# A change to a kernel

A Trainium2 kernel in raw Bass. Each change is traced through the code before it is run; then its result is given, and at the end why.

## The inputs

The reference program's inputs, by name, type and shape:

~~~text
L0_attn_x: float32 [4, 512, 128]
L0_attn_qkv_w: float32 [384, 128]
L0_attn_qkv_b: float32 [384]
L0_attn_proj_w: float32 [128, 128]
L0_attn_proj_b: float32 [128]
L0_ffn_w_gate: int32 [384, 128]
L0_ffn_w_up: int32 [384, 128]
L0_ffn_w_down: int32 [128, 384]
L1_attn_Wq: float32 [128, 128]
L1_attn_bq: float32 [128]
L1_attn_Wk: float32 [128, 128]
L1_attn_bk: float32 [128]
L1_attn_Wv: float32 [128, 128]
L1_attn_bv: float32 [128]
L1_attn_Wo: float32 [128, 128]
L1_attn_bo: float32 [128]
L1_attn_src_blocks: int32 [3]
L1_attn_tgt_blocks: int32 [3]
L1_ffn_gate_w: float32 [8, 128]
L1_ffn_gate_proj_w: float32 [8, 256, 128]
L1_ffn_up_proj_w: float32 [8, 256, 128]
L1_ffn_down_proj_w: float32 [8, 128, 256]
~~~

## The kernel

This version passes the check below. Parts that the changes do not touch are left out, as marked.

~~~python
from contextlib import ExitStack
import concourse.bass as bass
from concourse import mybir
F32 = mybir.dt.float32
BF16 = mybir.dt.bfloat16
I32 = mybir.dt.int32
ALU = mybir.AluOpType
ACT = mybir.ActivationFunctionType
AX_X = mybir.AxisListType.X
P = 128
EPS = 1e-5
MASKED = -1e30
def build(nc, x, qkv_wT, qkv_b, proj_wT, proj_b, wg_T, wu_T, wd_T, Wq_T, bq, Wk_T, bk, Wv_T, bv, Wo_T, bo,
          src_blocks, tgt_blocks, router_T, eg_T, eu_T, ed_T, out):
    B, S, D = x.shape
    H, HD = 16, 8
    NT = S // P
    G = 4
    STEPS = H // G
    HID = wg_T.shape[1]
    HB = HID // P
    E, EH = eg_T.shape[1], eg_T.shape[2]
    EB = EH // P
    T = B * S
    CAP = int(1.25 * T / E)
    NB = S // 64
    SLOT = 64
    ROWS = 96
    M_ROW, MASK_ROW = 48, 64
    QSCALE = HD ** -0.5
    NSRC = src_blocks.shape[0]
    x_mid = nc.dram_tensor("x_mid", (B, S, D), F32, kind="Internal").ap()
    v_bounce = nc.dram_tensor("v_bounce", (S, D), F32, kind="Internal").ap()
    with ExitStack() as ctx:
        def sb(name, shape, dt=F32):
            return ctx.enter_context(nc.sbuf_tensor(name, shape, dt))
        def sem(name):
            return ctx.enter_context(nc.semaphore(name))
# ... lines 39 to 85 left out
        QO = sb("QO", [ROWS, H, S], BF16)
        KO = sb("KO", [ROWS, H, S], BF16)
        Vp = sb("Vp", [P, NT, H, 32])
        PT = sb("PT", [P, 4, 2, S])
# ... lines 90 to 109 left out
        ps = ctx.enter_context(nc.psum_tensor("ps", [P, 8, 512], F32))
        def ps_bf(bank):
            return ps[:, bank, :].bitcast(BF16)
        MX_BANK, PV_BANK, SIDE_BANK = 4, 6, 7
        ROUTER_BANK, FIRST_MX_BANK = 3, 6
        K_BANK = 0
        LOGIT_BANK = 5
# ... lines 117 to 140 left out
        N_LOAD = 16 * len(loads)
        N_FIRST = 16 * len(first_loads)
        def first_setup_sync(sp):
            for dst, src in first_loads:
                sp.dma_start(dst, src).then_inc(first_loaded, 16)
        def setup_sync(sp):
            for dst, src in loads:
                sp.dma_start(dst, src).then_inc(loaded, 16)
        def first_setup_pool(pool):
            pool.memset(zero_b[:], 0.0).then_inc(zeros, 1)
            pool.memset(eps_t[:], EPS).then_inc(zeros, 1)
            pool.memset(neg_half[:], -0.5).then_inc(zeros, 1)
            pool.wait_ge(zeros, N_ZERO)
            for n, t in enumerate((ident, ident_bf)):
                pool.memset(t[:], 0.0).then_inc(consts, 1)
                pool.wait_ge(consts, 2 * n + 1)
                pool.affine_select(out=t[:], in_=t[:], compare_op=ALU.not_equal, fill=1.0, base=0,
                                   pattern=[[-1, P]], channel_multiplier=1).then_inc(consts, 1)
# ... lines 159 to 189 left out
        N_ZERO, N_IDENT, N_CONST, N_CLEARED = 3, 4, 14, 6
        def scale_q(eng, layer):
            eng.tensor_scalar(w_qkv[layer][:, 0:D], w_qkv[layer][:, 0:D], QSCALE, None, ALU.mult)
            return eng.tensor_scalar(b_qkv[layer][:, 0:D], b_qkv[layer][:, 0:D], QSCALE, None, ALU.mult)
        def first_setup_vector(dve):
            dve.wait_ge(first_loaded, N_FIRST)
            scale_q(dve, 0).then_inc(first_ready, 1)
            dve.wait_ge(first_ready, 1)
            dve.memset(KO[64:96], 0.0).then_inc(operands_cleared, 1)
        def setup_scalar(act):
            act.wait_ge(zeros, N_ZERO)
            act.copy(QO[64:96], zero_b[64:96].unsqueeze(2).to_broadcast([32, H, S])).then_inc(operands_cleared, 1)
        def setup_vector(dve):
            n = [0]
            def link(ins):
                n[0] += 1
                ins.then_inc(dve_setup, 1)
                dve.wait_ge(dve_setup, n[0])
# ... lines 208 to 229 left out
        def dequantize(pool):
            pool.wait_ge(loaded, N_LOAD)
            for n_w, (i, f) in enumerate(((wg_i, wg), (wu_i, wu), (wd_i, wd))):
                pool.tensor_copy(f[:], i[:]).then_inc(pool_setup, 1)
                pool.wait_ge(pool_setup, n_w + 1)
                pool.tensor_scalar(f[:], f[:], 1.0 / 127.0, None, ALU.mult)
            scale_q(pool, 1).then_inc(ready, 1)
# ... lines 237 to 290 left out
        EXPS = 2 * NT
        M_DMAS = 3
        V_DMAS = 16 * NT * STEPS
        MAXES = NT * G
        def head(s, g):
            return G * s + g
        def max_bank(s, i):
            return (FIRST_MX_BANK if s < 2 else MX_BANK) + i % 2
        def qkv_bank(n, t):
            return t if n is FIRST else SIDE_BANK
        def operand_bank(n, side, j):
            if j < 2:
                return MX_BANK + side
            return K_BANK if side == 1 and n.beside == 0 else ROUTER_BANK
        def turned_max_bank(s):
            return ROUTER_BANK if s == 0 else SIDE_BANK
        def gate_ups(L):
            return HB if L == 0 else E * EB
        def gate_up_weights(L, n):
            if L == 0:
                return wg[:, n * P:(n + 1) * P], wu[:, n * P:(n + 1) * P]
            e, i = n // EB, n % EB
            return eg[:, e, i * P:(i + 1) * P], eu[:, e, i * P:(i + 1) * P]
        def gu_bank(m):
            return m % 3
        class Unit:
            def __init__(self, L, b, beside=None):
                self.L, self.b, self.u = L, b, B * L + b
                self.beside = L if beside is None else beside
        FIRST = Unit(0, 0)
        def load_x(sp, n):
            if n.L == 1:
                sp.wait_ge(stored, 16 * n.b + 32)
            src = (x if n.L == 0 else x_mid)[n.b]
            sp.dma_start(x_next[:], src.rearrange("(t p) d -> p t d", p=P)).then_inc(x_loaded, 16)
        def max_rows_in(sp, w, s):
            sp.wait_ge(mT_ready, STEPS * w.u + s + 1)
            for i in range(3):
                sp.dma_start(QO[M_ROW + i:M_ROW + i + 1, G * s:G * s + G, :],
                             mT[G * i:G * i + G, s % 2, :]).then_inc(m_rows, 16)
        def place_values_1(sp, n):
            sp.wait_ge(pv_done, NT * STEPS * n.u)
            sp.wait_ge(qkv_read, NT * n.u + NT)
            sp.dma_start(v_bounce.rearrange("(t p) d -> p t d", p=P), v_nat[:]).then_inc(v_stored, 16)
            sp.wait_ge(v_stored, 16 * n.b + 16)
            v_pos = v_bounce.rearrange("(h k t) (c d) -> k (t c) h d", h=H, k=NT, c=H)
            for k in range(NT):
                for s in range(STEPS):
                    heads, c = slice(G * s, G * s + G), s % 2
                    sp.dma_start(Vp[:, k, heads, HD * c:HD * c + HD], v_pos[k][:, heads, :]).then_inc(v_loaded, 16)
        def store_x(sp, w):
            sp.wait_ge(unit_done, w.u + 2)
            dst = (x_mid if w.L == 0 else out)[w.b]
            sp.dma_start(dst.rearrange("(t p) d -> p t d", p=P), x_out[:]).then_inc(stored, 16)
        def sync_unit(sp, w, n):
            if n is not None:
                sp.wait_ge(x_taken, 2 * w.u + 2)
                load_x(sp, n)
            for s in range(1, STEPS):
                max_rows_in(sp, w, s)
            if n is not None and n.L == 1:
                place_values_1(sp, n)
            if n is not None:
                max_rows_in(sp, n, 0)
            store_x(sp, w)
        def reciprocal_deviation(pool, n):
            pool.wait_ge(mv_ready, n.u + 1)
            pool.tensor_tensor(var_eps[:], mv[:, :, 1], eps_t[:], ALU.add).then_inc(rstd_ready, 1)
            pool.wait_ge(rstd_ready, 2 * n.u + 1)
            pool.tensor_tensor(rstd[:], var_eps[:], neg_half[:], ALU.pow).then_inc(rstd_ready, 1)
        def take_x(pool, w):
            pool.wait_ge(unit_done, w.u + 1)
            pool.tensor_tensor(pool_taker[:, 0], eps_t[:], eps_t[:], ALU.add)
            pool.tensor_tensor(x_in[:], x_next[:], b_proj[w.L][:].unsqueeze(1).to_broadcast([P, NT, D]),
                               ALU.add).then_inc(x_taken, 1)
            pool.tensor_copy(xnT[:], xnT_next[:]).then_inc(x_taken, 1)
        def fill_slots(pool, n):
            pool.wait_ge(p3_ready, n.u + 1)
            pool.tensor_tensor(pool_taker[:, 1], eps_t[:], eps_t[:], ALU.add)
            slot_copy(pool, n, 2, 0).then_inc(R_ready, 1)
        def place_values_0(pool, n):
            if n is not FIRST:
                pool.wait_ge(pv_done, NT * STEPS * n.u)
                pool.tensor_tensor(pool_taker[:, 4], eps_t[:], eps_t[:], ALU.add)
            for c in range(2):
                src = v_nat[:].rearrange("p t (a c g d) -> p c (t a) g d", a=2, c=2, g=G)[:, c]
                dst = Vp[:].rearrange("p t (a c g) f -> p c (t a) g f", c=2, g=G)[:, c, :, :, HD * c:HD * c + HD]
                pool.tensor_copy(dst, src).then_inc(v_placed, 1)
        def pool_unit(pool, w, n):
            take_x(pool, w)
            if n is not None:
                reciprocal_deviation(pool, n)
                fill_slots(pool, n)
                if n.L == 0:
                    place_values_0(pool, n)
        def xnT_mms(pe, n):
            pe.wait_ge(xn_ready, n.u + 1)
            for t in range(NT):
                last = pe.transpose(ps[:, SIDE_BANK, t * P:(t + 1) * P], xn[:, t, :], ident[:])
            last.then_inc(xnT_ps, 1)
        def qkv_mm(pe, n, t):
            if t == 0:
                pe.wait_ge(xnT_ready, n.u + 1)
            elif n is not FIRST:
                pe.wait_ge(qkv_read, NT * n.u + t)
            pe.matmul(ps[:, qkv_bank(n, t), 0:3 * D], xnT_next[:, t * P:(t + 1) * P], w_qkv[n.L][:],
                      start=True, stop=True).then_inc(qkv_ps, 1)
        def operand_transposes(pe, n, side, j):
            ps_done, copied, other, R = ((q_ps, q_copied, k_copied, Rq), (k_ps, k_copied, q_copied, Rk))[side]
            bank = operand_bank(n, side, j)
            if (side, j) == (0, 0):
                pe.wait_ge(R1_ready, 5 * n.u + 5)
                pe.wait_ge(R_ready, n.u + 1)
            if j == 1 or (j == 3 and n.beside == 0):
                pe.wait_ge(copied, 8 * n.u + 2 * j)
            elif j >= 2 and (side, j) != (0, 2) and n.beside == 1:
                pe.wait_ge(other, 8 * n.u + (2 * j + 2 if side == 1 else 2 * j))
            Rv = R[:].rearrange("p (t h) s -> p t (h s)", t=NT)
            for i in range(2 * NT):
                t, c = (i % NT, G * j + 2 * (i // NT)) if n.L == 0 else (j, 2 * i)
                last = pe.transpose(ps_bf(bank)[:, i * P:(i + 1) * P], Rv[:, t, c * SLOT:(c + 2) * SLOT], ident_bf[:])
            last.then_inc(ps_done, 1)
        def max_mm(pe, w, s, i):
            qt, g = i // G, i % G
            if s == 0 and i == 0:
                if w.L == 1:
                    pe.wait_ge(rows_in, 16)
                pe.wait_ge(q_copied, 8 * w.u + 4)
                pe.wait_ge(k_copied, 8 * w.u + 4)
            if s == 2 and i == 0:
                pe.wait_ge(q_copied, 8 * w.u + 8)
                pe.wait_ge(k_copied, 8 * w.u + 8)
            if s > 0 or i >= 2:
                pe.wait_ge(max_read, MAXES * (STEPS * w.u + s) + i - 1)
            h = head(s, g)
            pe.matmul(ps[:, max_bank(s, i), :], QO[:, h, qt * P:(qt + 1) * P], KO[:, h, :],
                      start=True, stop=True).then_inc(max_ps, 1)
        def max_transposes(pe, w, s):
            pe.wait_ge(m_split, STEPS * w.u + s + 1)
            if s == 0:
                pe.wait_ge(k_copied, 8 * w.u + 8)
            for t in range(NT):
                last = pe.transpose(ps_bf(turned_max_bank(s))[0:3 * G, t * P:(t + 1) * P],
                                    mp[:, s % 2, t].rearrange("p i g -> p (i g)"), ident_bf[:])
            last.then_inc(mT_ps, 1)
        def score_mm(pe, w, s, k, g):
            i = 2 * k + g // 2
            if g % 2 == 0 and (s > 0 or i >= 2):
                pe.wait_ge(exp_done, EXPS * (STEPS * w.u + s) + i - 1)
            h = head(s, g)
            mm = pe.matmul(ps[:, 2 * (i % 2) + g % 2, :], KO[:, h, k * P:(k + 1) * P], QO[:, h, :],
                           start=True, stop=True)
            if g % 2 == 1:
                mm.then_inc(st_ps, 1)
        def value_mms(pe, w, s, k):
            pe.wait_ge(exp_done, EXPS * (STEPS * w.u + s) + 2 * k + 2)
            if s == 2 and k == 0:
                pe.wait_ge(o_copied, 2 * w.u + 1)
            if s == 0 and k == 0:
                if w.L == 0:
                    pe.wait_ge(v_placed, 2 * w.u + 2)
                else:
                    pe.wait_ge(v_loaded, V_DMAS * (w.b + 1))
            for g in range(G):
                last = pe.matmul(ps[32 * g:32 * g + 32, PV_BANK, :], Vp[:, k, head(s, g), :],
                                 PT[:, (2 * k + g // 2) % 4, g % 2, :],
                                 start=(s % 2 == 0 and k == 0), stop=(s % 2 == 1 and k == NT - 1))
            last.then_inc(pv_done, 1)
        def gate_up(pe, w, i, between=None):
            L, NG = w.L, gate_ups(w.L)
            for m, weight, done in ((2 * i, gate_up_weights(L, i)[0], gate_ps), (2 * i + 1, gate_up_weights(L, i)[1], up_ps)):
                before = m - 3
                if before >= 0:
                    pe.wait_ge((h_ready if before % 2 else silu_done)[L], NG * w.b + before // 2 + 1)
                pe.matmul(ps[:, gu_bank(m), :], weight, xnT[:], start=True, stop=True).then_inc(done[L], 1)
                if between is not None and m % 2 == 0:
                    between()
        def out_transposes(pe, w):
            for t in range(NT):
                for a in range(2):
                    c0 = ((t % 2) * 2 + a) * P
                    last = pe.transpose(ps[:, 4 + t // 2, c0:c0 + P], o_sb[:, a, t * P:(t + 1) * P], ident[:])
            last.then_inc(oT_ps, 1)
        def normalized_transposes(pe, w):
            pe.wait_ge(on_ready, w.u + 1)
            for t in range(NT):
                last = pe.transpose(ps[:, 4, t * P:(t + 1) * P], o_nat[:, t, :], ident[:])
            last.then_inc(onT_ps, 1)
        def out_mms_0(pe, w):
            pe.wait_ge(onT_ready, w.u + 1)
            pe.wait_ge(h_ready[0], HB * w.b + HB)
            for t in range(NT):
                tok = slice(t * P, (t + 1) * P)
                pe.matmul(ps[:, 5, tok], o_T[:, tok], w_proj[0][:], start=True, stop=False)
                for i in range(HB):
                    last = pe.matmul(ps[:, 5, tok], hT[:, 0, i, tok], wd[:, i, :], start=False, stop=(i == HB - 1))
                if t == NT - 1:
                    last.then_inc(y_ps[0], 1)
                yield t
        def out_mms_1(pe, w):
            pe.wait_ge(onT_ready, w.u + 1)
            for t in range(NT):
                tok = slice(t * P, (t + 1) * P)
                last = pe.matmul(ps[:, 5, tok], o_T[:, tok], w_proj[1][:], start=True, stop=True)
            last.then_inc(y_ps[1], 1)
        def router_mms(pe, w):
            pe.wait_ge(x_taken, 2 * w.u + 2)
            pe.wait_ge(max_read, MAXES * (STEPS * w.u + STEPS))
            for t in range(NT):
                last = pe.matmul(ps[:, LOGIT_BANK, t * E:(t + 1) * E], xnT[:, t * P:(t + 1) * P], w_router[:],
                                 start=True, stop=True)
            last.then_inc(logit_ps, 1)
        def rank_mms(pe, w):
            pe.wait_ge(oh_ready, w.b + 1)
            oh2 = oh[:].rearrange("p t k e -> p (t k e)")
            n_oh = NT * 2 * E
            pe.matmul(ps[:, ROUTER_BANK, 64:64 + n_oh], tri[:], oh2, start=True, stop=True)
            pe.matmul(ps[:, ROUTER_BANK, 128:128 + n_oh], ones_bf[:], oh2,
                      start=True, stop=True).then_inc(rank_ps, 1)
        def expert_out(pe, w, e):
            pe.wait_ge(h_ready[1], E * EB * w.b + (e + 1) * EB)
            if e >= 1:
                pe.wait_ge(y_read, E * w.b + e)
            for t in range(NT):
                tok = slice(t * P, (t + 1) * P)
                for i in range(EB):
                    last = pe.matmul(ps[:, 4 + e % 2, tok], hT[:, e % 2, i, tok], ed[:, e, i, :],
                                     start=(i == 0), stop=(i == EB - 1))
            last.then_inc(y_ps[1], 1)
        TURNS = ((0, 1), (1, 0), (2, 0))
        def side_mms(pe, w, n, s, k):
            if (w.L, s, k) == (1, 2, 0):
                router_mms(pe, w)
            if (s, k) in TURNS:
                if n is not None and s == 1:
                    pe.wait_ge(xnT_ready, n.u + 1)
                if n is not None and s == 2:
                    pe.wait_ge(qkv_read, NT * n.u + 3)
                max_transposes(pe, w, s + 1)
            if n is not None:
                if (s, k) == (0, 3):
                    pe.wait_ge(mT_ready, STEPS * w.u + 2)
                    xnT_mms(pe, n)
                tiles = {(1, 1): 0, (1, 2): 1, (1, 3): 2, (2, 1): 3}
                if (s, k) in tiles:
                    if k == 1:
                        pe.wait_ge(mT_ready, STEPS * w.u + s + 2)
                    qkv_mm(pe, n, tiles[s, k])
                if (s, k) in ((3, 2), (3, 3)):
                    if (w.L, k) == (1, 2):
                        pe.wait_ge(lg_ready, w.b + 1)
                    for side in range(2):
                        operand_transposes(pe, n, side, k - 2)
        def first_maxima(pe, n, i):
            if n is not None:
                max_mm(pe, n, i // MAXES, i % MAXES)
                if i == (MAXES + 4 if n.beside == 0 else 2 * MAXES - 4):
                    max_transposes(pe, n, 0)
        def first_scores(pe, n):
            if n is not None:
                pe.wait_ge(mT_ready, STEPS * n.u + 1)
                pe.wait_ge(m_rows, 16 * M_DMAS * (STEPS * n.u + 1))
                for g in range(G):
                    score_mm(pe, n, 0, 0, g)
        ROUTE_LINKS = 34
        def tensor_unit(pe, w, n):
            for s in range(STEPS):
                if s > 0:
                    pe.wait_ge(m_rows, 16 * M_DMAS * (STEPS * w.u + s + 1))
                for k in range(NT):
                    if (s, k) == (0, 0):
                        pe.wait_ge(max_read, MAXES * (STEPS * w.u + 2))
                        pe.wait_ge(unit_done, w.u + 1)
                    for g in range(G):
                        if s + 2 < STEPS:
                            max_mm(pe, w, s + 2, G * k + g)
                        if (s, k) != (0, 0):
                            score_mm(pe, w, s, k, g)
                    side_mms(pe, w, n, s, k)
                    if k > 0:
                        value_mms(pe, w, s, k - 1)
                value_mms(pe, w, s, NT - 1)
            def operands(side, j):
                if n is not None:
                    operand_transposes(pe, n, side, j)
            def maxima(a, z):
                for i in range(a, z):
                    first_maxima(pe, n, i)
            pe.wait_ge(x_taken, 2 * w.u + 2)
            pe.wait_ge(ready, 1)
            gate_up(pe, w, 0)
            if w.L == 1:
                rank_mms(pe, w)
            gate_up(pe, w, 1)
            pe.wait_ge(o_copied, 2 * w.u + 2)
            maxima(0, 2)
            out_transposes(pe, w)
            if w.L == 0:
                maxima(2, 4)
                gate_up(pe, w, 2, lambda: maxima(4, 5))
                operands(0, 2)
                maxima(5, 7)
                pe.wait_ge(h_ready[0], HB * w.b + 2)
                operands(1, 2)
                maxima(7, 9)
                normalized_transposes(pe, w)
                maxima(9, 12)
                operands(0, 3)
                maxima(12, 14)
                operands(1, 3)
                maxima(14, 17)
                for t in out_mms_0(pe, w):
                    maxima(17 + 2 * t, 19 + 2 * t)
                maxima(25, 29)
                first_scores(pe, n)
                maxima(29, 32)
            else:
                maxima(2, 4)
                gate_up(pe, w, 2)
                maxima(4, 6)
                normalized_transposes(pe, w)
                gate_up(pe, w, 3)
                maxima(6, 8)
                out_mms_1(pe, w)
                for e in range(E):
                    if e == E - 1:
                        pe.wait_ge(h_ready[1], E * EB * (w.b + 1))
                        first_scores(pe, n)
                    expert_out(pe, w, e)
                    if e + 2 < E:
                        at = 8 + 4 * e
                        gate_up(pe, w, (e + 2) * EB)
                        maxima(at, at + 2)
                        gate_up(pe, w, (e + 2) * EB + 1)
                        if e == 0:
                            pe.wait_ge(route_chain, ROUTE_LINKS * (w.b + 1))
                        if e < 4:
                            operands(e % 2, 2 + e // 2)
                        maxima(at + 2, at + 4)
        def xnT_copy(act, n):
            act.wait_ge(xnT_ps, n.u + 1)
            act.copy(xnT_next[:], ps[:, SIDE_BANK, :]).then_inc(xnT_ready, 1)
        def operand_copies(copy, wait, n, side, j):
            ps_done, copied, buf = ((q_ps, q_copied, QO), (k_ps, k_copied, KO))[side]
            bank = operand_bank(n, side, j)
            wait(ps_done, 4 * n.u + j + 1)
            for r in range(2):
                src = ps_bf(bank)[SLOT * r:SLOT * r + SLOT, :]
                heads = buf[0:SLOT, G * j:G * j + G]
                if n.L == 0:
                    src, dst = src.rearrange("p (i n) -> p i n", i=2), heads[:, r:G:2, :]
                else:
                    src = src.rearrange("p (i n) -> p i n", n=P)
                    dst = heads.rearrange("p h (t c) -> p c (h t)", c=H)[:, r:H:2, :]
                copy(dst, src).then_inc(copied, 1)
        def maxima_copy(act, w, s):
            act.wait_ge(mT_ps, STEPS * w.u + s + 1)
            act.copy(mT[:, s % 2, :], ps_bf(turned_max_bank(s))[0:3 * G, 0:S]).then_inc(mT_ready, 1)
        def exponential(act, w, s, i):
            act.wait_ge(st_ps, EXPS * (STEPS * w.u + s) + i + 1)
            if s > 0 or i >= 4:
                act.wait_ge(pv_done, NT * (STEPS * w.u + s) + i // 2 - 1)
            act.activation(PT[:, i % 4], ps[:, 2 * (i % 2):2 * (i % 2) + 2, :], ACT.Exp).then_inc(exp_done, 1)
        def output_copy(act, w, a):
            act.wait_ge(pv_done, NT * (STEPS * w.u + 2 * a + 2))
            act.copy(o_sb[:, a, :], ps[:, PV_BANK, :]).then_inc(o_copied, 1)
        def silu(act, w, i):
            L, NG = w.L, gate_ups(w.L)
            act.wait_ge(gate_ps[L], NG * w.b + i + 1)
            if i >= 2:
                act.wait_ge(h_ready[L], NG * w.b + i - 1)
            act.activation(sil[:, i % 2, :], ps[:, gu_bank(2 * i), :], ACT.Silu).then_inc(silu_done[L], 1)
        def onT_copy(act, w):
            act.wait_ge(onT_ps, w.u + 1)
            act.copy(o_T[:], ps[:, 4, :]).then_inc(onT_ready, 1)
        def scalar_unit(act, w, n):
            for s in range(STEPS):
                for i in range(EXPS):
                    exponential(act, w, s, i)
                    if (s, (i - 1) // 2) in TURNS and i % 2 == 1:
                        maxima_copy(act, w, s + 1)
                    if n is not None and (s, i) == (0, 7):
                        xnT_copy(act, n)
                    if (w.L, s, i) == (1, 2, 5):
                        act.wait_ge(lg_ready, w.b + 1)
                        act.activation(r_t[:, 1], r_t[:, 0], ACT.Exp).then_inc(rexp_done, 1)
                if s % 2 == 1:
                    output_copy(act, w, s // 2)
            def operands(side, j):
                if n is not None:
                    operand_copies(act.copy, act.wait_ge, n, side, j)
            silu(act, w, 0)
            silu(act, w, 1)
            silu(act, w, 2)
            if w.L == 0:
                operands(0, 2)
                operands(1, 2)
                onT_copy(act, w)
                operands(0, 3)
                operands(1, 3)
            else:
                onT_copy(act, w)
                silu(act, w, 3)
                for e in range(E - 2):
                    for i in range(EB):
                        silu(act, w, (e + 2) * EB + i)
                    if e < 4:
                        operands(e % 2, 2 + e // 2)
            if n is not None:
                maxima_copy(act, n, 0)
        def statistics(dve, n):
            dve.wait_ge(x_loaded, 16 * n.u + 16)
            for t in range(NT):
                last = dve.bn_stats(stats[:, t, :], x_next[:, t, :])
            last.then_inc(stats_done, 1)
            dve.wait_ge(stats_done, n.u + 1)
            dve.tensor_copy(wait_taker[:], eps_t[:])
            for t in range(NT):
                last = dve.bn_aggr(mv[:, t, :], stats[:, t, :])
            last.then_inc(mv_ready, 1)
        def normalize(dve, n):
            dve.wait_ge(rstd_ready, 2 * n.u + 2)
            for t in range(NT):
                last = dve.tensor_scalar(xn[:, t, :], x_next[:, t, :], mv[:, t, 0:1], rstd[:, t:t + 1],
                                         ALU.subtract, ALU.mult)
            last.then_inc(xn_ready, 1)
        def read_qkv(dve, n, t):
            dve.wait_ge(qkv_ps, NT * n.u + t + 1)
            bias = b_qkv[n.L]
            bank = qkv_bank(n, t)
            dve.tensor_tensor(qk[:, :, t, :], ps[:, bank, 0:2 * D].rearrange("p (i d) -> p i d", i=2),
                              bias[:, 0:2 * D].rearrange("p (i d) -> p i d", i=2), ALU.add)
            dve.tensor_tensor(v_nat[:, t, :], ps[:, bank, 2 * D:3 * D], bias[:, 2 * D:3 * D],
                              ALU.add).then_inc(qkv_read, 1)
        def slot_copy(eng, n, i, side):
            a, z, step = (((0, 3, 1), (2, 5, 1)), ((3, 6, 2), (1, 6, 4)), ((4, 5, 1), (0, 1, 1)))[i][side]
            slots = (Rq, Rk)[side][:, :, 0:48].rearrange("p n (s d) -> p n s d", d=HD)[:, :, a:z:step, :]
            return eng.tensor_copy(slots, part[i][:, side].unsqueeze(2).to_broadcast(
                [P, NT * H, len(range(a, z, step)), HD]))
        def split_qk(dve, n):
            flat = [t[:].rearrange("p q t d -> p (q t d)") for t in (qk, rest[0], rest[1])]
            parts = [t[:].rearrange("p q n d -> p (q n d)") for t in part]
            dve.wait_ge(qkv_read, NT * n.u + NT)
            for i in range(3):
                done = (p1_ready, p2_ready, p3_ready)[i]
                dve.tensor_copy(parts[i], flat[i]).then_inc(done, 1)
                dve.wait_ge(done, n.u + 1)
                if i < 2:
                    left = (r1_ready, r2_ready)[i]
                    dve.tensor_tensor(flat[i + 1], flat[i], parts[i], ALU.subtract).then_inc(left, 1)
                    dve.wait_ge(left, n.u + 1)
            for i, side in ((0, 0), (0, 1), (1, 0), (1, 1), (2, 1)):
                slot_copy(dve, n, i, side).then_inc(R1_ready, 1)
        def read_max(dve, w, s, i):
            dve.wait_ge(max_ps, MAXES * (STEPS * w.u + s) + i + 1)
            dve.tensor_reduce(mx[:, s % 2].rearrange("p t g -> p (t g)")[:, i:i + 1],
                              ps[:, max_bank(s, i), :], AX_X, ALU.max).then_inc(max_read, 1)
        def split_max(dve, w, s):
            m, r, p = mx[:, s % 2], mr[:, s % 2], mp[:, s % 2]
            base = 4 * (STEPS * w.u + s)
            dve.wait_ge(max_read, MAXES * (STEPS * w.u + s + 1))
            if s >= 2:
                dve.wait_ge(mT_ps, STEPS * w.u + s - 1)
            dve.tensor_scalar(p[:, :, 0, :], m, -1.0, None, ALU.mult).then_inc(m_chain, 1)
            dve.wait_ge(m_chain, base + 1)
            dve.scalar_tensor_tensor(out=r, in0=m, scalar=-1.0, in1=p[:, :, 0, :], op0=ALU.mult,
                                     op1=ALU.subtract).then_inc(m_chain, 1)
            dve.wait_ge(m_chain, base + 2)
            dve.tensor_copy(p[:, :, 1, :], r).then_inc(m_chain, 1)
            dve.wait_ge(m_chain, base + 3)
            dve.tensor_tensor(r, r, p[:, :, 1, :], ALU.subtract).then_inc(m_chain, 1)
            dve.wait_ge(m_chain, base + 4)
            dve.tensor_copy(p[:, :, 2, :], r).then_inc(m_split, 1)
        def attention_out(dve, w):
            dve.wait_ge(oT_ps, w.u + 1)
            oT = ps[:, 4:6, :].rearrange("p k (n f) -> p (k n) f", f=P)
            dve.reciprocal(rden[:], oT.rearrange("p n (g f) -> p n g f", g=G)[:, :, :, 16:18]).then_inc(rden_ready, 1)
            dve.wait_ge(rden_ready, w.u + 1)
            for a in range(2):
                for c in range(2):
                    src = oT.rearrange("p (t a) (g f) -> p a t g f", a=2, g=G)[:, a, :, :, HD * c:HD * c + HD]
                    dst = o_nat[:].rearrange("p t (s g d) -> p s t g d", g=G, d=HD)[:, 2 * a + c]
                    den = rden[:].rearrange("p (t a) g c -> p a c t g", a=2)[:, a, c]
                    last = dve.tensor_tensor(dst, src, den.unsqueeze(3).to_broadcast([P, NT, G, HD]), ALU.mult)
            last.then_inc(on_ready, 1)
        def gated(dve, w, i):
            L, NG = w.L, gate_ups(w.L)
            dve.wait_ge(up_ps[L], NG * w.b + i + 1)
            dve.wait_ge(silu_done[L], NG * w.b + i + 1)
            if L == 1 and i >= 2 * EB and i % EB == 0:
                dve.wait_ge(y_ps[1], (E + 1) * w.b + i // EB)
            dst = hT[:, 0, i, :] if L == 0 else hT[:, (i // EB) % 2, i % EB, :]
            dve.tensor_tensor(dst, ps[:, gu_bank(2 * i + 1), :], sil[:, i % 2, :], ALU.mult).then_inc(h_ready[L], 1)
        def chain(dve, sem_, base):
            links = [0]
            def link(ins):
                links[0] += 1
                ins.then_inc(sem_, 1)
                dve.wait_ge(sem_, base + links[0])
            return link, links
        def wide(v):
            return v.unsqueeze(2).to_broadcast([P, NT, E])
        def read_logits(dve, w, link):
            dve.wait_ge(logit_ps, w.b + 1)
            lg = ps[:, LOGIT_BANK, 0:NT * E].rearrange("p (t e) -> p t e", e=E)
            link(dve.tensor_reduce(r_s[:, 0], lg, AX_X, ALU.max))
            dve.tensor_tensor(r_t[:, 0], lg, wide(r_s[:, 0]), ALU.subtract).then_inc(lg_ready, 1)
# ... lines 798 to 802 left out
            for k in range(2):
                link(dve.tensor_reduce(r_s[:, 2 + k], r_p[:], AX_X, ALU.max))
                link(dve.tensor_tensor(r_t[:, 2], r_p[:], wide(r_s[:, 2 + k]), ALU.is_equal))
                link(dve.scalar_tensor_tensor(out=r_t[:, 3], in0=r_t[:, 2], scalar=-99.0, in1=iota_hi[:],
                                              op0=ALU.mult, op1=ALU.add))
                link(dve.tensor_reduce(r_s[:, 4], r_t[:, 3], AX_X, ALU.min))
                link(dve.tensor_tensor(oh[:, :, k, :], iota_e[:], wide(r_s[:, 4]), ALU.is_equal))
                if k == 0:
                    link(dve.scalar_tensor_tensor(out=r_p[:], in0=oh[:, :, 0, :], scalar=-2.0, in1=r_p[:],
                                                  op0=ALU.mult, op1=ALU.add))
            dve.tensor_tensor(r_s[:, 0], r_s[:, 2], r_s[:, 3], ALU.add).then_inc(oh_ready, 1)
            dve.wait_ge(oh_ready, w.b + 1)
            link(dve.tensor_scalar(r_s[:, 1], r_s[:, 0], 1e-9, None, ALU.add))
            link(dve.reciprocal(r_s[:, 0], r_s[:, 1]))
            link(dve.tensor_tensor(r_s[:, 5:7], r_s[:, 2:4], r_s[:, 0:1].to_broadcast([P, 2, NT]), ALU.mult))
        def combine_weights(dve, w, link):
            dve.wait_ge(rank_ps, w.b + 1)
            NK = 2 * E
            link(dve.tensor_copy(tot[:].rearrange("p t k -> p (t k)"), ps[:, ROUTER_BANK, 128:128 + NT * NK]))
            for t in range(NT):
                link(dve.tensor_tensor(rk[:, t, :], ps[:, ROUTER_BANK, 64 + t * NK:64 + (t + 1) * NK],
                                       carry[:, t % 2, :], ALU.add))
                link(dve.tensor_tensor(carry[:, (t + 1) % 2, :], carry[:, t % 2, :], tot[:, t, :], ALU.add))
            rk4 = rk[:].rearrange("p t (k e) -> p t k e", e=E)
            for k in range(2):
                link(dve.tensor_scalar(r_t[:, 2], rk4[:, :, k, :], float(CAP), None, ALU.is_le))
                link(dve.tensor_tensor(r_t[:, 3], r_t[:, 2], oh[:, :, k, :], ALU.mult))
                dst = comb[:] if k == 0 else r_t[:, 0]
                link(dve.tensor_tensor(dst, r_t[:, 3], wide(r_s[:, 5 + k]), ALU.mult))
            link(dve.tensor_tensor(comb[:], comb[:], r_t[:, 0], ALU.add))
        def residual(dve, w, bank):
            dve.wait_ge(stored, 16 * w.u + 16)
            dve.wait_ge(x_taken, 2 * w.u + 2)
            return dve.tensor_tensor(x_out[:], ps[:, bank, :].rearrange("p (t d) -> p t d", d=D), x_in[:], ALU.add)
        def first_maxima_read(dve, n, i):
            if n is not None:
                read_max(dve, n, i // MAXES, i % MAXES)
                if i % MAXES == MAXES - 1:
                    split_max(dve, n, i // MAXES)
        def vector_unit(dve, w, n):
            for s in range(2, STEPS):
                for k in range(NT):
                    for g in range(G):
                        read_max(dve, w, s, G * k + g)
                    if n is not None:
                        if (s, k) == (2, 1):
                            statistics(dve, n)
                        if (s, k) == (2, 2):
                            normalize(dve, n)
                        if s == 3 and k >= 1:
                            read_qkv(dve, n, k - 1)
                split_max(dve, w, s)
            if w.L == 1:
                link, links = chain(dve, route_chain, ROUTE_LINKS * w.b)
                read_logits(dve, w, link)
            if n is not None:
                read_qkv(dve, n, 3)
                split_qk(dve, n)
                if (w.L, n.L) == (0, 1):
                    setup_vector(dve)
            if w.L == 1:
                choose_experts(dve, w, link)
            if n is not None:
                for j in range(2):
                    for side in range(2):
                        operand_copies(dve.tensor_copy, dve.wait_ge, n, side, j)
            def maxima(a, z):
                for i in range(a, z):
                    first_maxima_read(dve, n, i)
            gated(dve, w, 0)
            maxima(0, 2)
            attention_out(dve, w)
            gated(dve, w, 1)
            if w.L == 0:
                maxima(2, 7)
                gated(dve, w, 2)
                maxima(7, 25)
                dve.wait_ge(y_ps[0], w.b + 1)
                residual(dve, w, 5).then_inc(unit_done, 1)
                maxima(25, 32)
            else:
                maxima(2, 4)
                gated(dve, w, 2)
                maxima(4, 8)
                gated(dve, w, 3)
                combine_weights(dve, w, link)
                assert links[0] == ROUTE_LINKS, links[0]
                dve.wait_ge(y_ps[1], (E + 1) * w.b + 1)
                residual(dve, w, 5).then_inc(y_read, 1)
                for e in range(E):
                    at = 8 + 4 * e
                    if e + 2 < E:
                        gated(dve, w, (e + 2) * EB)
                    dve.wait_ge(y_ps[1], (E + 1) * w.b + e + 2)
                    dve.wait_ge(y_read, E * w.b + e + 1)
                    for t in range(NT):
                        last = dve.scalar_tensor_tensor(
                            out=x_out[:, t, :], in0=ps[:, 4 + e % 2, t * P:(t + 1) * P],
                            scalar=comb[:, t, e:e + 1], in1=x_out[:, t, :], op0=ALU.mult, op1=ALU.add)
                    last.then_inc(y_read if e + 1 < E else unit_done, 1)
                    if e + 2 < E:
                        maxima(at, at + 2)
                        gated(dve, w, (e + 2) * EB + 1)
                        maxima(at + 2, at + 4)
        def all_units(eng, unit):
            with eng.Fori(0, B - 1) as b:
                unit(eng, Unit(0, b), Unit(0, b + 1))
            unit(eng, Unit(0, B - 1), Unit(1, 0, beside=0))
            with eng.Fori(0, B - 1) as b:
                unit(eng, Unit(1, b), Unit(1, b + 1))
            unit(eng, Unit(1, B - 1), None)
        block = ctx.enter_context(nc.Block())
        @block.sync
        def _(sp):
            load_x(sp, FIRST)
            first_setup_sync(sp)
            setup_sync(sp)
            sp.sem_inc(unit_done, 1)
            sp.sem_inc(stored, 16)
            sp.wait_ge(consts, N_CONST)
            sp.wait_ge(operands_cleared, 2)
            sp.dma_start(KO[MASK_ROW:MASK_ROW + NB, :, :],
                         onehot_k[:].unsqueeze(1).to_broadcast([NB, H, S])).then_inc(key_rows_in, 16)
            max_rows_in(sp, FIRST, 0)
            with sp.Fori(0, B - 1) as b:
                sync_unit(sp, Unit(0, b), Unit(0, b + 1))
            w, n = Unit(0, B - 1), Unit(1, 0, beside=0)
            sp.wait_ge(x_taken, 2 * w.u + 2)
            load_x(sp, n)
            for s in range(1, STEPS):
                max_rows_in(sp, w, s)
            sp.wait_ge(pv_done, NT * STEPS * n.u)
            sp.wait_ge(mask_ready, 1)
            sp.dma_start(QO[MASK_ROW:MASK_ROW + NB, :, :],
                         mask_q[:].unsqueeze(1).to_broadcast([NB, H, S])).then_inc(rows_in, 16)
            place_values_1(sp, n)
            max_rows_in(sp, n, 0)
            store_x(sp, w)
            with sp.Fori(0, B - 1) as b:
                sync_unit(sp, Unit(1, b), Unit(1, b + 1))
            sync_unit(sp, Unit(1, B - 1), None)
            sp.wait_ge(stored, 16 * 2 * B + 16)
        @block.gpsimd
        def _(pool):
            first_setup_pool(pool)
            reciprocal_deviation(pool, FIRST)
            setup_pool(pool)
            fill_slots(pool, FIRST)
            place_values_0(pool, FIRST)
            dequantize(pool)
            all_units(pool, pool_unit)
        @block.vector
        def _(dve):
            dve.wait_ge(zeros, N_ZERO)
            statistics(dve, FIRST)
            normalize(dve, FIRST)
            first_setup_vector(dve)
            for t in range(NT):
                read_qkv(dve, FIRST, t)
            dve.wait_ge(cleared, N_CLEARED)
            split_qk(dve, FIRST)
            for j in range(2):
                for side in range(2):
                    operand_copies(dve.tensor_copy, dve.wait_ge, FIRST, side, j)
            for i in range(2 * MAXES):
                first_maxima_read(dve, FIRST, i)
            all_units(dve, vector_unit)
        @block.scalar
        def _(act):
            setup_scalar(act)
            xnT_copy(act, FIRST)
            for j in range(2, 4):
                for side in range(2):
                    operand_copies(act.copy, act.wait_ge, FIRST, side, j)
            maxima_copy(act, FIRST, 0)
            all_units(act, scalar_unit)
        @block.tensor
        def _(pe):
            pe.wait_ge(consts, N_IDENT)
            xnT_mms(pe, FIRST)
            pe.wait_ge(first_ready, 1)
            for t in range(NT):
                qkv_mm(pe, FIRST, t)
            pe.wait_ge(consts, N_CONST)
            pe.wait_ge(cleared, N_CLEARED)
            for j in range(2):
                for side in range(2):
                    operand_transposes(pe, FIRST, side, j)
            pe.wait_ge(key_rows_in, 16)
            for i in range(2 * MAXES):
                if i % 6 == 2 and i < 24:
                    operand_transposes(pe, FIRST, i // 6 % 2, 2 + i // 12)
                first_maxima(pe, FIRST, i)
            first_scores(pe, FIRST)
            with pe.Fori(0, B - 1) as b:
                tensor_unit(pe, Unit(0, b), Unit(0, b + 1))
            tensor_unit(pe, Unit(0, B - 1), Unit(1, 0, beside=0))
            with pe.Fori(0, B - 1) as b:
                tensor_unit(pe, Unit(1, b), Unit(1, b + 1))
            tensor_unit(pe, Unit(1, B - 1), None)
def kernel(L0_attn_x, L0_attn_qkv_w, L0_attn_qkv_b, L0_attn_proj_w, L0_attn_proj_b, L0_ffn_w_gate, L0_ffn_w_up,
           L0_ffn_w_down, L1_attn_Wq, L1_attn_bq, L1_attn_Wk, L1_attn_bk, L1_attn_Wv, L1_attn_bv, L1_attn_Wo,
           L1_attn_bo, L1_attn_src_blocks, L1_attn_tgt_blocks, L1_ffn_gate_w, L1_ffn_gate_proj_w,
           L1_ffn_up_proj_w, L1_ffn_down_proj_w):
    import numpy as np
    import concourse.bacc as bacc
    from concourse.bass_utils import run_bass_kernel_spmd
    def T(a, *axes):
        return np.ascontiguousarray(np.transpose(np.asarray(a), axes or None))
    arrays = {
        "x": np.asarray(L0_attn_x),
        "qkv_wT": T(L0_attn_qkv_w), "qkv_b": np.asarray(L0_attn_qkv_b),
        "proj_wT": T(L0_attn_proj_w), "proj_b": np.asarray(L0_attn_proj_b),
        "wg_T": T(L0_ffn_w_gate), "wu_T": T(L0_ffn_w_up), "wd_T": T(L0_ffn_w_down),
        "Wq_T": T(L1_attn_Wq), "bq": np.asarray(L1_attn_bq),
        "Wk_T": T(L1_attn_Wk), "bk": np.asarray(L1_attn_bk),
        "Wv_T": T(L1_attn_Wv), "bv": np.asarray(L1_attn_bv),
        "Wo_T": T(L1_attn_Wo), "bo": np.asarray(L1_attn_bo),
        "src_blocks": np.asarray(L1_attn_src_blocks), "tgt_blocks": np.asarray(L1_attn_tgt_blocks),
        "router_T": T(L1_ffn_gate_w),
        "eg_T": T(L1_ffn_gate_proj_w, 2, 0, 1), "eu_T": T(L1_ffn_up_proj_w, 2, 0, 1),
        "ed_T": T(L1_ffn_down_proj_w, 0, 2, 1),
    }
    nc = bacc.Bacc("TRN2", target_bir_lowering=False, num_devices=1)
    args = {n: nc.dram_tensor("in_" + n, a.shape, mybir.dt.from_np(a.dtype), kind="ExternalInput").ap()
            for n, a in arrays.items()}
    out = nc.dram_tensor("out_y", arrays["x"].shape, F32, kind="ExternalOutput").ap()
    build(nc, out=out, **args)
    r = run_bass_kernel_spmd(nc, [{"in_" + n: a for n, a in arrays.items()}], core_ids=[0])
    return r.results[0]["out_y"]
~~~

## The check

Each version is built for the chip and then run in the instruction-level simulator with its race detector on. The run must end, and the outputs must be finite and agree with the reference within bounds. A version can fail by a data race, a semaphore race, a deadlock, NaN or inf, wrong values, a read of memory that it has not written, or a refusal by the build. The simulator fills memory that was never written with NaN and refuses most reads of bytes that still belong to an earlier tile. The race detector takes semaphore waits and drains, with what follows from them, as order. Queue order serves between TensorE's matmuls and transposes, except in the row-tile case below; on another engine it does not order a compute instruction's write after an earlier compute instruction's read, whatever the distance. It also counts as data races, when nothing orders them, two engines on one PSUM bank and 32-partition quadrant, reads included; two matmuls from different row tiles of one tiling mode into one bank and quadrant; and two Pool instructions in which different Q7 cores both read or both write the same 16 partitions, the cores being counted from each operand's start partition. A wait on an engine's compute instruction covers its earlier compute instructions. Most reads of SBUF or PSUM bytes last written under another tensor's name are refused, padding included.

## Change 1, to the kernel above

~~~diff
--- before.py
+++ after.py
@@ -544,7 +544,7 @@
         def first_maxima(pe, n, i):
             if n is not None:
                 max_mm(pe, n, i // MAXES, i % MAXES)
-                if i == (MAXES + 4 if n.beside == 0 else 2 * MAXES - 4):
+                if i == (MAXES + 3 if n.beside == 0 else 2 * MAXES - 4):
                     max_transposes(pe, n, 0)
         def first_scores(pe, n):
             if n is not None:
@@ -601,9 +601,8 @@
                 maxima(14, 17)
                 for t in out_mms_0(pe, w):
                     maxima(17 + 2 * t, 19 + 2 * t)
-                maxima(25, 29)
+                maxima(25, 32)
                 first_scores(pe, n)
-                maxima(29, 32)
             else:
                 maxima(2, 4)
                 gate_up(pe, w, 2)
~~~

### Trace

1. The diff, hunk by hunk.
 - Hunk 1, `first_maxima`: for units with `n.beside == 0`, `max_transposes(pe, n, 0)` moves from after max matmul i = MAXES + 4 to after MAXES + 3. With NT = G = 4 (`max_mm` uses `i // G` as the query tile, and S = 512 fills a bank), MAXES = 16, so 20 becomes 19. It touches `mp`, PSUM bank 3 (ROUTER_BANK), and the semaphores `m_split`, `k_copied`, `mT_ps`.
 - Hunk 2, `tensor_unit`, L = 0 branch: `first_scores` moves after all of `maxima(25, 32)` instead of between 28 and 29. It touches PSUM banks 0 to 3 (scores), 6 and 7 (maxima), and `mT_ready`, `m_rows`, `max_read`, `st_ps`.

2. Who runs hunk 1. `self.beside = L if beside is None else beside` gives 0 for `FIRST = Unit(0, 0)`, for every `Unit(0, b + 1)`, and for `Unit(1, 0, beside=0)`. There are two call sites: the loop over `2 * MAXES` in the tensor block for FIRST, and `maxima` in `tensor_unit` with w.L = 0. Both have to be traced.

3. What the moved call waits for. `pe.wait_ge(m_split, STEPS * w.u + s + 1)` and, for s = 0, `pe.wait_ge(k_copied, 8 * w.u + 8)`. Is `m_split` there by i = 19? `max_mm` for i = 19 is s = 1, i = 3, and waits `max_read` >= 16*(4u + 1) + 2, that is, two reads of step 1. The Vector queue issues `split_max(n, 0)` after read 15 and before read 16, and that function waits only on earlier reads and its own `m_chain` (s < 2, so no `mT_ps`). This wait closes.

4. `k_copied` in `tensor_unit`, w.L = 0. `operands(1, 3)` is issued before `maxima(14, 17)`, and i = 19 comes in `maxima(17 + 2 * t, 19 + 2 * t)` at t = 1, which covers 19 and 20. The last K transposes precede the wait, and ScalarE issues `operands(1, 3)` without needing `mT_ps`. In the steady units the earlier position is harmless.

5. `k_copied` for FIRST. The loop is `if i % 6 == 2 and i < 24: operand_transposes(pe, FIRST, i // 6 % 2, 2 + i // 12)` followed by `first_maxima(pe, FIRST, i)`. By hand:
 - i = 2: side 0, j = 2
 - i = 8: side 1, j = 2
 - i = 14: side 0, j = 3
 - i = 20: side 1 (20 // 6 = 3), j = 3

 So K's last transposes are issued at i = 20, just before `first_maxima` of 20. At the old position, the wait followed them; at 19 it precedes them.

6. Can `k_copied` reach 8 in any other way? Each `operand_copies` adds 2 (`for r in range(2)`). For FIRST, Vector does j = 0, 1 and Scalar j = 2, 3. Side 1 with j = 0, 1, 2 gives 6. The fourth waits `wait(ps_done, 4 * n.u + j + 1)`, so `k_ps` >= 4, while only three `last.then_inc(ps_done, 1)` have been issued for side 1. The fourth lies behind the blocked wait on the same Tensor queue. The increments of `k_copied` shown all come from this function, and it is u = 0's own count, with no earlier unit contributing.

7. What the others do meanwhile. ScalarE stays in `operand_copies(..., FIRST, 1, 3)`, before `maxima_copy`. Vector stops at read 20, since matmul 20 is not issued. SP stays in `max_rows_in(sp, FIRST, 0)` on `mT_ready`. None of these can advance `k_ps`, so a closed cycle remains: PE waits for the eighth K copy, ScalarE waits for PE's transposes at i = 20. Could PE pass the wait by its reorder window? The Trainium skill says only LDWEIGHTS is pulled ahead while matmuls stay in program order, so a later transpose does not get past.

8. Hunk 2, briefly. Does delaying the scores stall the maxima? Maxima 29 to 31 wait only on `max_read`, and Vector's `maxima(25, 32)` follow `residual`, whose `y_ps[0]` comes from `out_mms_0`, already issued. Its `stored` count belongs to the previous unit's store. No link needs the scores. Banks: scores use 0 to 3, maxima of step 1 use 6 and 7, and bank 3's reader is covered by `mT_ready`. The next `tensor_unit` still starts after `first_scores`. This closes.

9. Before the hang, is there a race? Bank 3 is not written by the moved transposes, because the wait precedes them; the earlier matmuls are unchanged. Nothing precedes the stall.

10. Forecast: hunk 2 is benign, and hunk 1 is harmless in the steady units, but in the prologue PE blocks at i = 19 on `k_copied` >= 8 with at most 6 attainable. This is certain on every schedule, so a deadlock is expected in the first unit.

Verdict before the run: it deadlocks (chance of passing: 2 in 100).

### Result

The version deadlocked.

~~~text
DeadlockException: Deadlock detected!
simulate(): machine quiescent with 56 timeline(s) still parked — deadlock:
  core 0 I-2440: parked on SemWait { wait: SyncWait { sync_type: semaphore, id: 134, ant_name: Some("k_ps"), wait_mode: sem_ge_imm, wait_value: Some(4), wait_reg: None }, receive_overhead_ns: 8 }
  core 0 I-3450: parked on SemWait { wait: SyncWait { sync_type: semaphore, id: 136, ant_name: Some("k_copied"), wait_mode: sem_ge_imm, wait_value: Some(8), wait_reg: None }, receive_overhead_ns: 29 }
[cut]
~~~

## Trying a fix

Step 6 already found this: `k_ps` >= 4 is ScalarE's fourth K copy, `k_copied` >= 8 is PE's moved wait at i = 19, before the i = 20 transposes. The message is cut after these. The repair issues FIRST's operand transposes one index earlier, keeping `MAXES + 3`.

~~~diff
--- before.py
+++ after.py
@@ -990,5 +990,5 @@
             pe.wait_ge(key_rows_in, 16)
             for i in range(2 * MAXES):
-                if i % 6 == 2 and i < 24:
+                if i % 6 == 1 and i < 24:
                     operand_transposes(pe, FIRST, i // 6 % 2, 2 + i // 12)
                 first_maxima(pe, FIRST, i)
~~~

Sides and j stay the same at i = 1, 7, 13 and 19, so K's last transposes precede the wait in the same iteration. The i = 0 maximum has already waited for both copied counts of 4, and each j = 3 still waits for 6, so banks 0 and 3 stay guarded. The remaining risk is a fault in the delayed scores or the steady units that the early stall hid; none shows in the code. Chance of passing: 91 in 100.

The patched version passed the check.

The pass confirms that the prologue no longer stalls and that the later first scores and the steady units, which the hang had hidden, hold in the simulator; the patched version was not run on a chip. The patch cures the fault: the wait now follows its producers on the Tensor queue. It adds no wait and keeps both hunks, which no run tested apart. Of the four calls that it moves, only the last, from i = 20 to i = 19, bears on the fault.

## Why change 1 failed

A wait may not precede, on its own queue, the work that leads to it; this follows from the code. Before the change, the wait stood at i = 20, after the transposes issued in that same iteration. The Trainium skill keeps matmuls in program order, so a later transpose cannot pass the wait, and the same cycle is to be expected outside the simulator.

On a chip. The failing version was not run on one.

The trace in hindsight. The forecast was right. Steps 5 and 6 decided it, with the list of positions against the moved wait and the count that stops at 6, and both hold. Step 7 named both sides of the cycle. The failing run left step 8 open, since the hang comes first; the patched version keeps the moved `first_scores`, so its pass settles that doubt for the simulator. Step 6 counted only the printed increments of `k_copied`; that no left-out line adds one was assumed, and the parked wait for 8 agrees with it. S = 512 is given by the input list, as the second dimension of `L0_attn_x`.

To carry over. When a wait moves earlier in a queue that also issues its producers at computed loop positions, list those positions for the prologue as well as the steady loop, and check that the last producer comes before the wait.
